# A change to a kernel

A Trainium2 kernel in Tile. Each change is traced through the code before it is run; then its result is given, and at the end why.

## The inputs

From the reference program:

~~~python
kernel_name = 'mk_flamingo_gated_d1_seqx_r8_f94d82'
~~~

The reference program's inputs, by name, type and shape:

~~~text
x: float32 [64, 128, 128]
ctx_1024: float32 [64, 77, 128]
g_xattn: float32 [1]
g_ffn: float32 [1]
L0_xattn_Wk: float32 [128, 128]
L0_xattn_Wq: float32 [128, 128]
L0_xattn_Wv: float32 [128, 128]
L0_ffn_sim_matrix: float32 [128, 16]
L0_ffn_gates: float32 [16]
L0_ffn_q_proj: float32 [16, 128, 128]
L0_ffn_k_proj: float32 [16, 128, 128]
L0_ffn_v_proj: float32 [16, 128, 128]
L0_ffn_o_proj: float32 [16, 128, 128]
~~~

## The kernel

This version passes the check below. Parts that the changes do not touch are left out, as marked.

~~~python
import math
import numpy as np
from contextlib import ExitStack
import concourse.bass as bass
import concourse.tile as tile
from concourse import mybir
from concourse.masks import make_identity
from concourse._compat import with_exitstack
F32 = mybir.dt.float32
BF16 = mybir.dt.bfloat16
I32 = mybir.dt.int32
AF = mybir.ActivationFunctionType
ALU = mybir.AluOpType
AX = mybir.AxisListType
LN_EPS = 1e-5
NORM_EPS = 1e-12
@with_exitstack
def gated_xattn_moe_kernel(
    ctx: ExitStack,
    tc: tile.TileContext,
    x: bass.AP,
    cx: bass.AP,
# ... lines 23 to 34 left out
):
    nc = tc.nc
    B, T, C = x.shape
    S = cx.shape[1]
    E = sim.shape[1]
    P = 128
    assert T == P and C == P and S <= P
    G = 4
    NG = B // G
    NT = G * T
    RB = 8
    assert RB * E == P
    PAIRS = [
# ... lines 48 to 56 left out
    NPAIR = len(PAIRS)
    NTILE = B * T // P
    NFIX = 2 * NTILE
    NMORE = 104
    HALF = NTILE // 2
    SPARE = HALF - 1
    def grown(k):
        if k == 0:
            return 0, 0
        spread = 6 + 0.3 * k
        return max(0, math.ceil(1.44 * k - spread)), math.floor(1.44 * k + spread)
    def tiles_at(j):
        at = [t for t in range(HALF) if grown(t)[0] <= j < grown(t + 1)[1]]
        for k in range(HALF, 0, -1):
            if NMORE - grown(k)[1] <= j < NMORE - grown(k - 1)[0]:
                at.append(NTILE - k)
        if grown(HALF)[0] <= j < NMORE - grown(HALF)[0]:
            at.append(SPARE)
        return min(at), max(at)
    assert sorted(PAIRS) == [(a, b) for a in range(E) for b in range(a + 1, E)]
    NI = 256
    LIFT = 1024.0
    assert LIFT > G * T
    NOFF = 5
    NB = 16
    assert NFIX + NMORE <= NI and NFIX == P
    ROW = C + E
    SROW = ROW + 8
    SCALE = 1.0 / math.sqrt(C)
    LATER = mybir.DependencyInfo(mybir.DependencyClass.NoSync, mybir.DependencyReason.DATA)
    FP16 = mybir.dt.float16
    SYNC = mybir.DependencyInfo(mybir.DependencyClass.Sync, mybir.DependencyReason.DATA)
    IN_RANGE = "made on the chip from counts that add up to the number of tokens"
    const = ctx.enter_context(tc.tile_pool(name="const", bufs=1))
    dram = ctx.enter_context(tc.tile_pool(name="dram", bufs=1, space=bass.MemoryType.DRAM))
    xrow = dram.tile([B * T, ROW], F32, tag="xrow", name="xrow")
    qkvrow = dram.tile([B * T, 3 * C], F32, tag="qkvrow", name="qkvrow")
    orow = dram.tile([B * T, C], F32, tag="orow", name="orow")
    ident = const.tile([P, P], F32, tag="ident", name="ident")
    make_identity(nc, ident)
    WST = 4 * C
    w_all = const.tile([P, E, WST], F32, tag="w_all", name="w_all")
    w_flat = w_all.rearrange("p e c -> p (e c)")
    SLOT = {"q": 0, "k": 1, "v": 2, "o": 3}
    def proj(n, e):
        return w_all[:, e, SLOT[n] * C : (SLOT[n] + 1) * C]
    tg_x = const.tile([P, 1], F32, tag="tg_x", name="tg_x")
    tg_f = const.tile([P, 1], F32, tag="tg_f", name="tg_f")
    std = const.tile([P, B], F32, tag="std", name="std")
    flag = const.tile([1, 1], I32, tag="flag", name="flag")
    def softmax(small, psc, ex, n, scale=None, many=G, scaled=False):
        nm = small.tile([P, G], F32, tag="nm", name=f"nm_{n}")[:, :many]
        nc.vector.tensor_reduce(nm, psc, AX.X, ALU.max, negate=True)
        if scale is None and not scaled:
            nc.vector.tensor_scalar_mul(nm, nm, SCALE)
        elif scale is not None:
            nc.vector.tensor_mul(nm, nm, scale)
        sums = small.tile([P, G], F32, tag="sums", name=f"sums_{n}")[:, :many]
        for j in range(many):
            nc.scalar.activation(
# ... lines 117 to 119 left out
                bias=nm[:, j : j + 1],
                scale=scale[:, j : j + 1] if scale is not None else 1.0 if scaled else SCALE,
                accum_out=sums[:, j : j + 1],
            )
        return sums
    def transposed(bank, pool, src, rows, cols, tag, n, copy=None, many=G, later=None):
        pt = bank(f"pt_{tag}_{n}")
        for j in range(many):
# ... lines 128 to 132 left out
            if later is not None and j == 0:
                tc.add_manual_dep(made.ins, later.ins.name, LATER, reason="between stages")
        dst = pool.tile([cols, G * rows], F32, tag=tag, name=f"{tag}_{n}")
        (copy or nc.scalar.copy)(dst[:, : many * rows], pt[:cols, : many * rows])
        return dst
    def between(bank, n, old, kind):
        unused = bank("unused")
        for k in range(n):
            new = nc.tensor.matmul(unused[:, :P], ident, ident, start=True, stop=True)
            if k == 0:
                tc.add_manual_dep(new.ins, old.ins.name, kind, reason="between stages")
            else:
                tc.add_manual_dep(new.ins, done.ins.name, LATER, reason="between stages")
            done = new
        return done
    def by_batch(rows, b0, n, lo, hi):
        return rows[b0 * T : (b0 + n) * T, lo:hi].rearrange("(b t) c -> t b c", t=T)
    def in_steps(streams, at_once=1):
        running, step = [], 0
        while streams or running:
            for _ in range(at_once if step == 0 else 1):
                if streams:
                    running.append(streams.pop(0))
            for s in list(running):
                if next(s, "done") == "done":
                    running.remove(s)
            step += 1
    @with_exitstack
    def first_stage(ctx, keep, begun):
        con = ctx.enter_context(tc.tile_pool(name="con_a", bufs=1))
        io = ctx.enter_context(tc.tile_pool(name="io", bufs=8))
        rows = ctx.enter_context(tc.tile_pool(name="rows", bufs=5))
        work = ctx.enter_context(tc.tile_pool(name="work", bufs=3))
        small = ctx.enter_context(tc.tile_pool(name="small", bufs=6))
        route_p = ctx.enter_context(tc.tile_pool(name="route", bufs=2))
        ps = ctx.enter_context(tc.tile_pool(name="ps_a", bufs=8, space=bass.MemoryType.PSUM))
        def c(tag, shape, dtype=F32):
            return con.tile(shape, dtype, tag=tag, name=tag)
        def bank(name, dtype=F32):
            return ps.tile([P, 512 if dtype == F32 else 1024], dtype, tag="tmp", name=name)
        def iota(name, shape, pattern, base, mult, dtype=F32):
            raw = c(f"{name}_i", shape, I32)
            nc.gpsimd.iota(raw, pattern=pattern, base=base, channel_multiplier=mult)
            done = c(name, shape, dtype)
            nc.gpsimd.tensor_copy(done, raw)
            return done
        def load(g):
            xt = io.tile([P, G, ROW], F32, tag="xt", name=f"xt_{g}")
            nc.sync.dma_start(xt[:, :, 0:C], x[g * G : (g + 1) * G].rearrange("b t c -> t b c"))
            ct = io.tile([S, G, C], F32, tag="ct", bufs=4, name=f"ct_{g}")
            nc.sync.dma_start(ct, cx[g * G : (g + 1) * G].rearrange("b s c -> s b c"))
            return xt, ct
# ... lines 185 to 194 left out
        mhalf = c("mhalf", [P, 2 * RB])
        nc.gpsimd.memset(mhalf, -0.5)
        ones = c("ones", [P, P])
        nc.gpsimd.memset(ones, 1.0)
        centre = c("centre", [P, P])
        nc.vector.tensor_scalar(centre, ident, -1.0 / C, None, ALU.add)
        minus1 = c("minus1", [P, 1])
        nc.gpsimd.memset(minus1, -1.0)
        nc.scalar.activation(gate_sb, gate_sb, AF.Sigmoid)
        nc.scalar.activation(tg_x, tg_x, AF.Tanh)
# ... lines 205 to 221 left out
        nc.vector.tensor_scalar_max(sim_rn, pn[:, 0:E], NORM_EPS * NORM_EPS)
        nc.gpsimd.tensor_tensor(sim_rn, sim_rn, mhalf, ALU.pow)
        nc.vector.tensor_mul(sim_sq, sim_sb, sim_rn)
        nc.tensor.matmul(pn[:, E : 2 * E], centre, sim_sq, start=True, stop=True)
# ... lines 226 to 230 left out
        for k in range(3):
            nc.gpsimd.tensor_copy(keys[k][:, :, S:], sn[:, None, :].to_broadcast([P, G, E]))
        def routing_constants():
            rank = iota("rank", [P, E], [[-1, E]], E, 0)
            identb = c("identb", [P, P], BF16)
            nc.gpsimd.tensor_copy(identb, ident)
            onesb = c("onesb", [P, P], BF16)
            nc.gpsimd.memset(onesb, 1.0)
            below = keep.tile([P, P], F32, tag="below", name="below")
            nc.gpsimd.affine_select(
                below,
                ones,
# ... lines 243 to 248 left out
            belowb = keep.tile([P, P], BF16, tag="belowb", name="belowb")
            nc.gpsimd.tensor_copy(belowb, below)
            made["below"] = below
            made["lifted"] = c("lifted", [P, P], BF16)
# ... lines 253 to 256 left out
        def pair_constants():
# ... lines 258 to 264 left out
            member = keep.tile([NPAIR, E], BF16, tag="member", name="member")
# ... lines 266 to 276 left out
            for t in range(NTILE):
                table[[t, NTILE + t], 0] = t + 1
                table[[t, NTILE + t], 1] = NFIX - 2 - 3 * t + (0 if t < HALF else NFIX + NMORE)
                k = t + 1 if t < HALF else NTILE - t
                lo, hi = grown(k)
                table[t, 2:] = -2 * k - (lo + hi) / 2, ((hi - lo) / 2 + 0.25) ** 2
            table[NTILE, 2:] = -NFIX - NMORE / 2, (NMORE / 2 + 0.25) ** 2
            spread = keep.tile([NTILE, 3 * NTILE + 1], BF16, tag="spread", name="spread")
            limits = const.tile([P, 4], F32, tag="limits", name="limits")
# ... lines 286 to 290 left out
            rest = (SPARE * C, SPARE * 3 * C, SPARE * SROW, 0, SPARE * SROW + ROW)
            last = np.zeros((P, 1))
            last[:NOFF, 0] = rest
            rounds = np.repeat(T * NB * np.arange(B // NB)[None, :] - 1, P, 0)
            wide = np.concatenate([tok + T * (b % NB) + 1, t0, t0 + T, rounds, last], 1)
            facts = const.tile([P, wide.shape[1]], F32, tag="facts", name="facts")
            whole = np.repeat(np.concatenate([np.arange(P) - (P / 2 - 0.5), T * np.arange(NTILE)])[None, :], P, 0)
            whole_h = keep.tile([P, P + NTILE], FP16, tag="whole", name="whole")
# ... lines 299 to 311 left out
            items_b = const.tile([P, more.shape[1]], BF16, tag="items_b", name="items_b")
# ... lines 313 to 316 left out
        within = keep.tile([P, B], F32, tag="within", name="within")
        pairT = keep.tile([NPAIR, B * T], BF16, tag="pairT", name="pairT")
        in_group = keep.tile([NPAIR, NG], F32, tag="in_group", name="in_group")
        before = keep.tile([NPAIR, NG + 1], F32, tag="before", name="before")
        nc.gpsimd.memset(before[:, 0:1], 0.0)
        active = keep.tile([P, B], F32, tag="active", name="active")
        def statistics(st, src):
            for j in range(G):
                nc.vector.bn_stats(st[:, j, :], src[:, j, 0:C])
        def variance(st, n, nb, more=0.0):
            d, cv = (
                small.tile([P, RB], F32, tag=t, name=f"{t}_{n}")[:, 0:nb] for t in ("apart", "cv")
            )
            st = st[:, 0:nb, :]
            nc.vector.tensor_tensor(d, st[:, :, 1], st[:, :, 4], ALU.subtract)
            nc.vector.tensor_tensor(cv, st[:, :, 2], st[:, :, 5], ALU.add)
            nc.vector.scalar_tensor_tensor(d, d, C / 4.0, d, ALU.mult, ALU.mult)
            nc.vector.scalar_tensor_tensor(cv, cv, more, d, ALU.add, ALU.add)
            return cv
        def centre_weights(e):
            pc = bank(f"pc_{e}")
            at = w_all[:, e, 0 : 3 * C]
            nc.tensor.matmul(pc[:, : 3 * C], centre, at, start=True, stop=True)
            nc.scalar.copy(at, pc[:, : 3 * C])
        made = {"pairs": pair_constants()}
        WEIGHTS_AT = {3: ("q", q_proj), 5: ("k", k_proj), 7: ("v", v_proj), 9: ("o", o_proj)}
        unit_of = [(g // 2, g % 2, 2) for g in range(NG - 2)]
        unit_of += [(NG // 2 - 1, 0, 1), (NG // 2, 0, 1)]
        def group(g):
# ... lines 346 to 357 left out
            if h == 0:
                st = small.tile([P, RB, nc.vector.BN_STATS_DIM], F32, tag="st", name=f"st_x_{u}")
# ... lines 360 to 363 left out
            if h == 0:
                if n > 1:
                    statistics(st[:, G:nb, :], loaded[g + 1][0])
                rs_u = variance(st, f"x_{u}", nb, C * LN_EPS)
                nc.gpsimd.tensor_tensor(rs_u, rs_u, mhalf[:, 0:nb], ALU.pow)
                made[u] = (
                    rows.tile([P, RB, ROW], F32, tag="xr", name=f"xr_{u}"),
                    small.tile([P, RB, nc.vector.BN_STATS_DIM], F32, tag="st2", name=f"st2_{u}"),
# ... lines 372 to 380 left out
            vals = work.tile([S, G, ROW], F32, tag="vals", bufs=5, name=f"vals_{g}")
# ... lines 382 to 403 left out
            ex = work.tile([P, G, S], F32, tag="ex", name=f"ex_{g}")
# ... lines 405 to 408 left out
            gsum = small.tile([P, G], F32, tag="gsum", name=f"gsum_{g}")
# ... lines 410 to 441 left out
            rstd, rn, var, big = (
                small.tile([P, RB], F32, tag=t, name=f"{t}_{u}")[:, 0:nb]
# ... lines 444 to 446 left out
            nc.vector.scalar_tensor_tensor(big, var, NORM_EPS * NORM_EPS, cv, ALU.mult, ALU.max)
            nc.gpsimd.tensor_tensor(rn, big, mhalf[:, 0:nb], ALU.pow)
            yield
            yield
            rank, identb, onesb, belowb = made["route"]
            full = [P, nb, E]
            def t3(tag, dtype=F32):
                return route_p.tile([P, RB, E], dtype, tag=tag, name=f"{tag}_{u}")[:, 0:nb, :]
            def t2(tag):
                return route_p.tile([P, RB], F32, tag=tag, name=f"{tag}_{u}")[:, 0:nb]
            def over_experts(a):
                return a[:, :, None].to_broadcast(full)
            def over_batches(a):
                return a[:, None, :].to_broadcast(full)
            lg = t3("lg")
            read = nc.vector.tensor_tensor(lg, xr[:, :, C:ROW], over_experts(rn), ALU.mult)
            tc.add_manual_dep(read.ins, made["att"].ins.name, LATER, reason="power takes long")
            power = nc.gpsimd.tensor_tensor(rstd, var, mhalf[:, 0:nb], ALU.pow)
            tc.add_manual_dep(power.ins, read.ins.name, SYNC, reason="wanted later")
            nc.gpsimd.tensor_tensor(std[:, b_u : b_u + nb], var, rstd, ALU.mult)
            nc.vector.tensor_tensor(lg, lg, over_batches(gate_sb), ALU.subtract)
            w = t3("w")
# ... lines 469 to 472 left out
            for i in range(2):
# ... lines 474 to 483 left out
                nc.vector.tensor_tensor(one, over_batches(rank), over_experts(first), ALU.is_equal)
                picked.append(one)
                if i == 0:
                    left = t3("left")
# ... lines 488 to 494 left out
            twoT = work.tile([P, P], BF16, tag="twoT", name=f"twoT_{u}")[: nb * E, :]
# ... lines 496 to 510 left out
            at = work.tile([P, RB, NPAIR], BF16, tag="at", bufs=2, name=f"at_{u}")
            for k in range(n):
# ... lines 513 to 538 left out
                )
                nc.gpsimd.tensor_tensor(
                    before[:, gg + 1 : gg + 2],
                    before[:, gg : gg + 1],
# ... lines 543 to 562 left out
        most = small.tile([P, 1], F32, tag="most", name="most")
# ... lines 564 to 566 left out
        most1 = keep.tile([1, 1], F32, tag="most1", name="most1")
# ... lines 568 to 572 left out
    def belowb_of(made):
        return made["route"][3]
    @with_exitstack
    def order(ctx, begun, place_i, source, ahead):
        within, pairT, before, belowb, below, keep = (
            begun[n] for n in ("within", "pairT", "before", "belowb", "below", "keep")
        )
# ... lines 580 to 583 left out
        sp = ctx.enter_context(tc.tile_pool(name="order", bufs=1))
        ps = ctx.enter_context(tc.tile_pool(name="ps_o", bufs=1, space=bass.MemoryType.PSUM))
        def t(tag, shape, dtype=F32):
            return keep.tile(shape, dtype, tag=tag, name=tag)
        def bank(tag):
            return ps.tile([P, 512], F32, tag=tag, name=tag)
        MID, COARSE = P / 2 - 0.5, 1.5 * 2.0**30
# ... lines 591 to 627 left out
        nc.vector.tensor_tensor(place, place, pp2[:, :, 0], ALU.add)
        nc.vector.tensor_scalar(hi, place, COARSE, None, ALU.add)
        nc.vector.tensor_scalar(hi, hi, COARSE, None, ALU.subtract)
        nc.vector.tensor_tensor(lo, place, hi, ALU.subtract)
        met = const.tile([P, E], F32, tag="met", name="met")
        metT = t("metT", [E, P], BF16)
        nc.vector.tensor_scalar(met, pe[:, 0:E], 0.0, None, ALU.is_gt)
        nc.vector.tensor_scalar(metT, pe[:E, E : E + P], 0.0, None, ALU.is_gt)
        n_met, n_met_b = t("n_met", [NTILE, 1]), t("n_met_b", [NTILE, 1], BF16)
        nc.vector.tensor_reduce(n_met, met[:NTILE, :], AX.X, ALU.add)
        nc.vector.tensor_copy(n_met_b, n_met)
        pr = bank("pr")
        nc.tensor.matmul(pr[:, 0:E], metT, belowb[:E, :E], start=True, stop=True)
        nc.tensor.matmul(pr[:, E : E + 1], spread[:, :P], n_met_b, start=True, stop=True)
        nc.tensor.matmul(
            pr[: NTILE + 1, E + 1 : E + 2], spread[:, P:], n_met_b, start=True, stop=True
        )
        S1 = NTILE + 1
        odd, odd_b = t("odd", [S1, 1]), t("odd_b", [S1, 1], BF16)
        nc.vector.tensor_tensor(odd, pr[:S1, E + 1 : E + 2], limits[:S1, 2:3], ALU.add)
        nc.vector.tensor_tensor(odd, odd, odd, ALU.mult)
        nc.vector.tensor_tensor(odd_b, odd, limits[:S1, 3:4], ALU.is_gt)
        nc.tensor.matmul(
            pe[0:1, E + P : E + P + 1], odd_b, items_b[:S1, 0:1], start=True, stop=True
        )
        many = t("many", [1, 1])
        nc.vector.tensor_scalar(
            many, pe[0:1, E + P : E + P + 1], 0.5, float(E), ALU.is_gt, ALU.mult
        )
        nc.vector.tensor_tensor(flag, many, begun["most1"], ALU.add)
        pi = bank("pi")[:, : B // NB * NTILE].rearrange("p (r k) -> p r k", k=NTILE)
        at_lo = sp.tile([P, B, P], FP16, tag="at_lo", name="at_lo")
        at_hi = sp.tile([P, B, NTILE], FP16, tag="at_hi", name="at_hi")
        at_id = sp.tile([P, B, NTILE], FP16, tag="at_id", name="at_id")
        K = 8
        for b0 in range(0, B, K):
            r = slice(b0, b0 + K)
            nc.vector.tensor_tensor(
                at_hi[:, r, :],
                colh[:, None, :].to_broadcast([P, K, NTILE]),
                hi[:, r, None].to_broadcast([P, K, NTILE]),
                ALU.is_equal,
            )
            nc.vector.tensor_tensor(
                at_lo[:, r, :],
                col[:, None, :].to_broadcast([P, K, P]),
                lo[:, r, None].to_broadcast([P, K, P]),
                ALU.is_equal,
            )
            for b in range(b0, b0 + K):
                nc.scalar.mul(at_id[:, b, :], at_hi[:, b, :], ids[:, b : b + 1])
                last = nc.tensor.matmul(
                    pi[:, b // NB, :],
                    at_lo[:, b, :],
                    at_id[:, b, :],
                    start=(b % NB == 0),
                    stop=(b % NB == NB - 1),
                )
        between(lambda _: bank("po"), 8, last, LATER)
        R = [P, B // NB, NTILE]
        whose, found = t("whose", R), t("found", [P, NTILE])
        nc.vector.scalar_tensor_tensor(
            whose, pi, 0.0, rounds[:, :, None].to_broadcast(R), ALU.is_gt, ALU.mult
        )
        nc.vector.tensor_tensor(whose, whose, pi, ALU.add)
        nc.vector.tensor_reduce(found, whose.rearrange("p r k -> p k r"), AX.X, ALU.add)
        nc.vector.tensor_copy(source, found)
        nc.vector.tensor_scalar(place_i, place, MID, None, ALU.add)
        nc.vector.tensor_copy(ahead, pr[:, 0 : E + 1])
        begun.update(met=met)
    def list_items(sp, bank, ahead, met, limits, facts, items_b, items):
        def t(tag, shape, dtype=F32):
            return sp.tile(shape, dtype, tag=tag, name=tag)
        rest_off = facts[:NOFF, 3 * B + B // NB :]
        H = E // 2
        shift, later, nth2 = t("shift", [P, 1]), t("later", [P, E]), t("nth2", [P, E])
        nc.vector.tensor_tensor(shift, ahead[:, E : E + 1], limits[:, 1:2], ALU.add)
        nc.vector.tensor_scalar(later, ahead[:, 0:E], 1.0 - NTILE, shift, ALU.mult, ALU.add)
        nc.vector.scalar_tensor_tensor(nth2, ahead[:, 0:E], 1.5, later, ALU.is_gt, ALU.mult)
        nc.vector.scalar_tensor_tensor(
            nth2, ahead[:, 0:E], float(NTILE), nth2, ALU.mult, ALU.add
        )
        nth = t("nth", [P, H])
        for half in range(2):
            r = slice(half * NTILE, (half + 1) * NTILE)
            nc.vector.scalar_tensor_tensor(
                nth[r, :],
                nth2[r, :].rearrange("p (k h) -> p k h", h=2)[:, :, half],
                limits[r, 0:1],
                met[r, :].rearrange("p (k h) -> p k h", h=2)[:, :, half],
                ALU.add,
                ALU.mult,
            )
        parts = items_b[:, NI:].rearrange("p (i k o) -> p i k o", i=3, k=H)
        pf = bank("pf")
        for k in range(H):
            is_nth = sp.tile([P, NI], BF16, tag="is_nth", bufs=3, name=f"is_nth_{k}")
            nc.vector.tensor_scalar(
                is_nth, items_b[:, :NI], nth[:, k : k + 1], None, ALU.is_equal
            )
            for i in range(3):
                nc.tensor.matmul(
                    pf[:NOFF, :NI],
                    parts[:, i, k, :],
                    is_nth,
                    start=(k == 0 and i == 0),
                    stop=(k == H - 1 and i == 2),
                )
        nc.vector.tensor_scalar(items, pf[:NOFF, :NI], rest_off, None, ALU.add)
    LOADS = 8
    class Offsets:
        def __init__(self, engine, items, row, first, step=0, start=0, beyond=0):
            self.engine, self.items, self.row, self.first = engine, items, row, first
            self.step, self.start, self.end = step, start, start + beyond
            self.most = (E - 1) * WST if row == 3 else (NTILE - 1) * step + self.end
        def of(self, i):
            if i % LOADS == 0:
                at = self.first + i
                _, self.values = nc.values_load_multi_w_load_instructions(
                    self.items[self.row : self.row + 1, at : at + LOADS],
                    engines=(self.engine.engine,),
                    min_val=0,
                    max_val=self.most,
                    skip_runtime_bounds_check_because=IN_RANGE,
                )
            return self.values[i % LOADS]
        def tile_of(self, i):
            lo, hi = tiles_at(i) if self.first == NFIX else (i, i)
            return nc.s_assert_within(
                self.of(i),
                lo * self.step + self.start,
                hi * self.step + self.end,
                skip_runtime_bounds_check_because=IN_RANGE,
            )
    def in_turn(ready, fixed, more, store, writes, ahead):
        firsts = list(range(NTILE)) if writes else []
        if writes:
            adds = [(t, 1) for t in range(NTILE)]
        else:
            adds = [(0, 0)]
            for t in range(NTILE):
                adds += [(t + 1, 0)] * (t + 1 < NTILE) + [(t, 1)]
        j = known = stored = 0
        last, shared, run = (-1, -1), True, 0
        def do(lo, hi, is_shared, item):
            nonlocal known, last, shared, run
            while known < min(hi + ahead, NTILE):
                ready(known)
                known += 1
            item()
            last, shared, run = (lo, hi), is_shared, 0 if is_shared else run + 1
        while firsts or adds or j < NMORE:
            lo, hi = tiles_at(j) if j < NMORE else (NTILE, NTILE)
            free = lambda x, y: y < last[0] or x > last[1]
            may_share = j < NMORE and not (firsts and firsts[0] <= hi)
            may_add = adds and adds[0][0] < lo
            may_write = firsts and firsts[0] <= hi + 6
            early = j == 0 and adds[0][0] < (firsts[0] - 1 if writes else 3)
            late = may_add and lo >= HALF and adds[0][0] + 2 < lo and run == 1
            choices = [
                (late and free(adds[0][0], adds[0][0]), "add"),
                (early and not writes, "add"),
                (may_share and not shared and free(lo, hi), "share"),
                (may_add and free(adds[0][0], adds[0][0]), "add"),
                (early and free(adds[0][0], adds[0][0]), "add"),
                (may_write and free(firsts[0], firsts[0]), "write"),
                (may_share, "share"),
                (bool(firsts), "write"),
                (True, "add"),
            ]
            kind = next(what for ok, what in choices if ok)
            if kind == "share":
                do(lo, hi, True, lambda: more(j))
                j += 1
            elif kind == "write":
                t = firsts.pop(0)
                do(t, t, False, lambda: fixed(t, 0))
            else:
                t, k = adds.pop(0)
                do(t, t, False, lambda: fixed(t, k))
            done = tiles_at(j)[0] if j < NMORE else NTILE
            done = min([done] + [t for t, _ in adds])
            while stored < done:
                store(stored)
                stored += 1
        assert stored == NTILE
    def apart(made, new):
        for old in made:
            tc.declare_no_dep(new.ins, old.ins, reason="other rows")
        made.append(new)
    def behind(read, written):
        for s in written:
            tc.add_manual_dep(read.ins, s.ins.name, SYNC, reason="rows from all over")
    @with_exitstack
    def project(ctx, source, items, given, xg, acc):
        xt_pool = ctx.enter_context(tc.tile_pool(name="xt_b", bufs=1))
        slots = ctx.enter_context(tc.tile_pool(name="slots", bufs=8))
        ps = ctx.enter_context(tc.tile_pool(name="ps_b", bufs=8, space=bass.MemoryType.PSUM))
        xT = xt_pool.tile([P, NTILE * P], F32, tag="xT", name="xT")
        nc.vector.memset(xg.rearrange("p (t c) -> p t c", c=SROW)[:, :, ROW:], 0.0)
        def fetch(t):
            nc.gpsimd.indirect_dma_start(
                xg[:, t * SROW : t * SROW + ROW],
                None,
                xrow,
                bass.IndirectOffsetOnAxis(ap=source[:, t : t + 1], axis=0),
            )
        def ready(t):
            pt = ps.tile([P, 512], F32, tag="tmp", name=f"ptx_{t}")
            nc.tensor.transpose(pt[:, :P], xg[:, t * SROW : t * SROW + C], ident)
            nc.scalar.copy(xT[:, t * P : (t + 1) * P], pt[:, :P])
        made = []
        def store(t):
            apart(
                made,
                nc.gpsimd.indirect_dma_start(
                    qkvrow,
                    bass.IndirectOffsetOnAxis(ap=source[:, t : t + 1], axis=0),
                    acc[:, t * 3 * C : (t + 1) * 3 * C],
                    None,
                ),
            )
            if t + LEAD < NTILE:
                fetch(t + LEAD)
        at_x = Offsets(nc.scalar, items, 0, NFIX, P)
        at_acc = Offsets(nc.vector, items, 1, NFIX, 3 * C)
        at_w = [Offsets(nc.tensor, items, 3, first) for first in (0, NTILE, NFIX)]
        at_s = [Offsets(nc.vector, items, 4, first, SROW, C, E) for first in (0, NTILE, NFIX)]
        LEAD = 36
        for t in range(LEAD):
            fetch(t)
        def bank(name):
            return ps.tile([P, 512], F32, tag="tmp", name=name)
        list_items(xt_pool, bank, *given, items)
        def weighted(name, slot, w, s, there, add):
            py = ps.tile([P, 512], F32, tag="tmp", name=name)
            products.append(nc.tensor.matmul(
                py[:, : 3 * C], slot, w_flat[:, bass.ds(w, 3 * C)], start=True, stop=True
            ))
            scale = xg[:, bass.ds(s, 1)]
            if add:
                nc.vector.scalar_tensor_tensor(
                    there, py[:, : 3 * C], scale, there, ALU.mult, ALU.add
                )
            else:
                nc.vector.tensor_scalar(there, py[:, : 3 * C], scale, None, ALU.mult)
        def fixed(t, k):
            weighted(
                f"py_{t}_{k}",
                xT[:, t * P : (t + 1) * P],
                at_w[k].of(t),
                at_s[k].tile_of(t),
                acc[:, t * 3 * C : (t + 1) * 3 * C],
                k > 0,
            )
        def more(i):
            slot = slots.tile([P, P], F32, tag="slot", name=f"slot_{i}")
            nc.scalar.copy(slot, xT[:, bass.ds(at_x.tile_of(i), P)])
            there = acc[:, bass.ds(at_acc.tile_of(i), 3 * C)]
            weighted(f"pm_{i}", slot, at_w[2].of(i), at_s[2].tile_of(i), there, True)
        products = []
        in_turn(ready, fixed, more, store, True, 3)
        return made, products[-1]
    @with_exitstack
    def attend(ctx, place_i, stored, last_product, acc):
        io = ctx.enter_context(tc.tile_pool(name="io_c", bufs=5))
        work = ctx.enter_context(tc.tile_pool(name="work_c", bufs=3))
        small = ctx.enter_context(tc.tile_pool(name="small_c", bufs=4))
        ps = ctx.enter_context(tc.tile_pool(name="ps_c", bufs=8, space=bass.MemoryType.PSUM))
        def bank(name):
            return ps.tile([P, 512], F32, tag="tmp", name=name)
        sizes = [1, 1, 2] + [G] * (NG - 1)
        assert sum(sizes) == B
        starts = [sum(sizes[:g]) for g in range(len(sizes))]
        def load(g):
            b0, n = starts[g], sizes[g]
            qkv = acc[:, b0 * 3 * C : (b0 + n) * 3 * C].rearrange("p (b c) -> p b c", b=n)
            queue = nc.scalar if g == 1 else nc.sync
            behind(queue.dma_start(qkv, by_batch(qkvrow, b0, n, 0, 3 * C)), stored)
            return qkv
        loaded = {g: load(g) for g in range(5)}
        made = []
        idle = between(bank, 42, last_product, LATER)
        def group(g):
            b0, n = starts[g], sizes[g]
            qkv = loaded.pop(g)
            if g + 5 < len(sizes):
                loaded[g + 5] = load(g + 5)
            scale = lambda to, at: nc.scalar.mul(to, at, SCALE)
            qT = transposed(
                bank, work, qkv[:, :, 0:C], P, C, "qT", g, copy=scale, many=n,
                later=idle if g == 0 else None,
            )
            kT = transposed(
                bank, work, qkv[:, :, C : 2 * C], P, C, "kT", g, copy=nc.vector.tensor_copy, many=n
            )
            yield
            psc = bank(f"psc2_{g}").rearrange("p (b s) -> p b s", s=P)[:, :n, :]
            for j in range(n):
                nc.tensor.matmul(
                    psc[:, j, :],
                    qT[:, j * P : (j + 1) * P],
                    kT[:, j * P : (j + 1) * P],
                    start=True,
                    stop=True,
                )
            ex = work.tile([P, G, T], F32, tag="ex2", name=f"ex2_{g}")[:, :n, :]
            sums = softmax(small, psc, ex, f"f_{g}", many=n, scaled=True)
            yield
            gsum = small.tile([P, G], F32, tag="gsum2", name=f"gsum2_{g}")[:, :n]
            nc.vector.reciprocal(gsum, sums)
            nc.vector.scalar_tensor_tensor(
                gsum, gsum, tg_f, std[:, b0 : b0 + n], ALU.mult, ALU.mult
            )
            exT = transposed(bank, work, ex, P, P, "ex2T", g, many=n)
            yield
            po = bank(f"po_{g}").rearrange("p (b c) -> p b c", c=C)[:, :n, :]
            for j in range(n):
                nc.tensor.matmul(
                    po[:, j, :],
                    exT[:, j * P : (j + 1) * P],
                    qkv[:, j, 2 * C : 3 * C],
                    start=True,
                    stop=True,
                )
            o = io.tile([P, G, C], F32, tag="o", name=f"o_{g}")
            nc.vector.tensor_tensor(
                o[:, :n, :], po, gsum[:, :, None].to_broadcast([P, n, C]), ALU.mult
            )
            for j in range(n):
                b = b0 + j
                apart(
                    made,
                    nc.gpsimd.indirect_dma_start(
                        orow,
                        bass.IndirectOffsetOnAxis(ap=place_i[:, b : b + 1], axis=0),
                        o[:, j, :],
                        None,
                    ),
                )
        in_steps([group(g) for g in range(len(sizes))], 2)
        return made
    @with_exitstack
    def output(ctx, source, items, xg, scattered, acc):
        io = ctx.enter_context(tc.tile_pool(name="io_d", bufs=6))
        slots = ctx.enter_context(tc.tile_pool(name="slots_d", bufs=8))
        ps = ctx.enter_context(tc.tile_pool(name="ps_d", bufs=8, space=bass.MemoryType.PSUM))
        oT = acc[:, : NTILE * P]
        rows_out = out.rearrange("b t c -> (b t) c")
        sizes = {0: 1, 1: 1, 2: 2}
        sizes.update({t: G for t in range(G, NTILE, G)})
        def bank(name):
            return ps.tile([P, 512], F32, tag="tmp", name=name)
        idle = between(bank, 18, scattered[-4], SYNC)
        def fetch(t):
            n = sizes[t]
            og = io.tile([P, G, C], F32, tag="og", name=f"og_{t}")[:, :n, :]
            queue = nc.scalar if t == 1 else nc.sync
            behind(queue.dma_start(og, by_batch(orow, t, n, 0, C)), scattered)
            pt = bank(f"pto_{t}")
            for j in range(n):
                new = nc.tensor.transpose(pt[:, j * P : (j + 1) * P], og[:, j, :], ident)
                if t == 0:
                    tc.add_manual_dep(new.ins, idle.ins.name, LATER, reason="between stages")
            nc.scalar.copy(oT[:, t * P : (t + n) * P], pt[:, : n * P])
        made = []
        def store(t):
            apart(
                made,
                nc.gpsimd.indirect_dma_start(
                    rows_out,
                    bass.IndirectOffsetOnAxis(ap=source[:, t : t + 1], axis=0),
                    xg[:, t * SROW : t * SROW + C],
                    None,
                ),
            )
        at_x = Offsets(nc.scalar, items, 0, NFIX, P)
        at_acc = Offsets(nc.vector, items, 2, NFIX, SROW)
        at_w = [Offsets(nc.tensor, items, 3, first) for first in (0, NTILE, NFIX)]
        at_s = [Offsets(nc.vector, items, 4, first, SROW, C, E) for first in (0, NTILE, NFIX)]
        def ready(t):
            if t in sizes:
                fetch(t)
        def weighted(name, slot, w, s, there):
            py = ps.tile([P, 512], F32, tag="tmp", name=name)
            nc.tensor.matmul(
                py[:, :C], slot, w_flat[:, 3 * C :][:, bass.ds(w, C)], start=True, stop=True
            )
            scale = xg[:, bass.ds(s, 1)]
            nc.vector.scalar_tensor_tensor(there, py[:, :C], scale, there, ALU.mult, ALU.add)
        def fixed(t, k):
            there = xg[:, t * SROW : t * SROW + C]
            weighted(
                f"pz_{t}_{k}", oT[:, t * P : (t + 1) * P], at_w[k].of(t), at_s[k].tile_of(t), there
            )
        def more(i):
            slot = slots.tile([P, P], F32, tag="slot", name=f"slot_{i}")
            nc.scalar.copy(slot, oT[:, bass.ds(at_x.tile_of(i), P)])
            there = xg[:, bass.ds(at_acc.tile_of(i), C)]
            weighted(f"pn_{i}", slot, at_w[2].of(i), at_s[2].tile_of(i), there)
        in_turn(ready, fixed, more, store, False, 3)
    @with_exitstack
    def dense(ctx):
        io = ctx.enter_context(tc.tile_pool(name="io_f", bufs=2))
        work = ctx.enter_context(tc.tile_pool(name="work_f", bufs=1))
        small = ctx.enter_context(tc.tile_pool(name="small_f", bufs=2))
        scaled = ctx.enter_context(tc.tile_pool(name="scaled", bufs=4))
        wide = ctx.enter_context(tc.tile_pool(name="wide", bufs=1))
        rows = ctx.enter_context(
            tc.tile_pool(name="rows_f", bufs=2, space=bass.MemoryType.DRAM)
        )
        ps_acc = ctx.enter_context(
            tc.tile_pool(name="ps_acc", bufs=4, space=bass.MemoryType.PSUM)
        )
        ps = ctx.enter_context(tc.tile_pool(name="ps_f", bufs=4, space=bass.MemoryType.PSUM))
        def bank(name):
            return ps.tile([P, 512], F32, tag="tmp", name=name)
        for g in range(NG):
            xw = io.tile([P, G, ROW], F32, tag="xw", name=f"xw_{g}")
            nc.sync.dma_start(xw, by_batch(xrow, g * G, G, 0, ROW))
            x1 = xw[:, :, 0:C]
            xT = transposed(bank, work, xw[:, :, 0:C], P, C, "xTd", g)
            wT = transposed(bank, work, xw[:, :, C:ROW], P, E, "wTd", g)
            row = rows.tile([E, NT], F32, tag="row", name=f"row_{g}")
            nc.sync.dma_start(row, wT)
            wb = wide.tile([P, E, NT], F32, tag="wb", name=f"wb_{g}")
            for e0 in range(0, E, 4):
                nc.sync.dma_start(
                    wb[:, e0 : e0 + 4, :], row[e0 : e0 + 4, :].partition_broadcast(P)
                )
            acc = {n: ps_acc.tile([P, NT], F32, tag="acc", name=f"acc_{n}_{g}") for n in "qkv"}
            for e in range(E):
                xs = scaled.tile([P, NT], F32, tag="xs", name=f"xs_{g}_{e}")
# ... lines 1061 to 1066 left out
            for n in "qkv":
                qkvT[n] = work.tile([P, G, T], F32, tag=f"{n}Td", name=f"{n}Td_{g}")
# ... lines 1069 to 1075 left out
            ex = work.tile([P, G, T], F32, tag="ex3", name=f"ex3_{g}")
            sums = softmax(small, psc, ex, f"d_{g}")
            gsum = small.tile([P, G], F32, tag="gsum3", name=f"gsum3_{g}")
# ... lines 1079 to 1092 left out
            oT = work.tile([P, NT], F32, tag="oTd", name=f"oTd_{g}")
            nc.scalar.copy(oT, po)
            acc_o = ps_acc.tile([P, NT], F32, tag="acc", name=f"acc_o_{g}")
            for e in range(E):
                zs = scaled.tile([P, NT], F32, tag="xs", name=f"zs_{g}_{e}")
# ... lines 1098 to 1101 left out
            yT = work.tile([P, G, T], F32, tag="yTd", name=f"yTd_{g}")
# ... lines 1103 to 1116 left out
    place_i = const.tile([P, B], I32, tag="place_i", name="place_i")
    source = const.tile([P, NTILE], I32, tag="source", name="source")
    items = const.tile([NOFF, NI], I32, tag="items", name="items")
    ahead = const.tile([P, E + 1], F32, tag="ahead", name="ahead")
    begun = {}
    with tc.tile_pool(name="keep_a", bufs=1) as keep:
        first_stage(keep, begun)
        acc_pool = ctx.enter_context(tc.tile_pool(name="acc", bufs=1, side="right"))
        acc = acc_pool.tile([P, NTILE * 3 * C], F32, tag="acc", name="acc")
        order(begun, place_i, source, ahead)
        most_active = nc.values_load(
            flag[0:1, 0:1],
            min_val=0,
            max_val=2 * E,
            skip_runtime_bounds_check_because="a count of experts, and E",
        )
    with tc.If(most_active < 3) as sparse:
        with tc.tile_pool(name="ordered", bufs=1) as ordered:
            xg = ordered.tile([P, NTILE * SROW], F32, tag="xg", name="xg")
# ... lines 1136 to 1142 left out
_INS = [
# ... lines 1144 to 1157 left out
_OUTS = [((64, 128, 128), "float32")]
def kernel(**inputs):
# ... lines 1160 to 1166 left out
    for name in _INS:
        a = _np.ascontiguousarray(inputs[name])
        arrays[f"in_{name}_dram"] = a
        args.append(nc.dram_tensor(f"in_{name}_dram", a.shape, _mybir.dt.from_np(a.dtype), kind="ExternalInput").ap())
    for i, (shape, dtype) in enumerate(_OUTS):
        dt = _mybir.dt.from_np(_np.dtype(dtype))
        args.append(nc.dram_tensor(f"out_{i}_dram", shape, dt, kind="ExternalOutput").ap())
# ... lines 1174 to 1179 left out
~~~

## The check

Each version is built for the chip and then run in the instruction-level simulator with its race detector on. The run must end, and the outputs must be finite and agree with the reference within bounds. A version can fail by a data race, a semaphore race, a deadlock, NaN or inf, wrong values, a read of memory that it has not written, or a refusal by the build. The simulator fills memory that was never written with NaN and refuses most reads of bytes that still belong to an earlier tile. Tile gives a tile its slot at its first write; tiles of one tag take their slots in the order in which the code first writes them, while other ready work may be reordered; a deadlock over slots is found when the kernel is built.

## Change 1, to the kernel above

~~~diff
--- before.py
+++ after.py
@@ -825,13 +825,20 @@
         ps = ctx.enter_context(tc.tile_pool(name="ps_b", bufs=8, space=bass.MemoryType.PSUM))
         xT = xt_pool.tile([P, NTILE * P], F32, tag="xT", name="xT")
         nc.vector.memset(xg.rearrange("p (t c) -> p t c", c=SROW)[:, :, ROW:], 0.0)
+        sent = []
+        def in_order(new, last=None):
+            kind = "gather" if last is None else "store"
+            if sent and sent[-1][0] != kind:
+                tc.add_manual_dep(new.ins, sent[-1][1].ins.name, LATER, reason="order of POOL")
+            sent.append((kind, new))
+            return new
         def fetch(t):
-            nc.gpsimd.indirect_dma_start(
+            in_order(nc.gpsimd.indirect_dma_start(
                 xg[:, t * SROW : t * SROW + ROW],
                 None,
                 xrow,
                 bass.IndirectOffsetOnAxis(ap=source[:, t : t + 1], axis=0),
-            )
+            ))
         def ready(t):
             pt = ps.tile([P, 512], F32, tag="tmp", name=f"ptx_{t}")
             nc.tensor.transpose(pt[:, :P], xg[:, t * SROW : t * SROW + C], ident)
@@ -840,12 +847,12 @@
         def store(t):
             apart(
                 made,
-                nc.gpsimd.indirect_dma_start(
+                in_order(nc.gpsimd.indirect_dma_start(
                     qkvrow,
                     bass.IndirectOffsetOnAxis(ap=source[:, t : t + 1], axis=0),
                     acc[:, t * 3 * C : (t + 1) * 3 * C],
                     None,
-                ),
+                ), t),
             )
             if t + LEAD < NTILE:
                 fetch(t + LEAD)
@@ -853,7 +860,7 @@
         at_acc = Offsets(nc.vector, items, 1, NFIX, 3 * C)
         at_w = [Offsets(nc.tensor, items, 3, first) for first in (0, NTILE, NFIX)]
         at_s = [Offsets(nc.vector, items, 4, first, SROW, C, E) for first in (0, NTILE, NFIX)]
-        LEAD = 36
+        LEAD = 28
         for t in range(LEAD):
             fetch(t)
         def bank(name):
~~~

### Trace

1. The hunks in the diff's order.
   - Hunk 1 adds the list `sent` and the helper `in_order`. The helper puts a `LATER` (NoSync) edge on the POOL DMA just traced, towards the previous one, when the kind changes. It also wraps the gather in `fetch`, which writes `xg[:, t*SROW : t*SROW+ROW]`.
   - Hunk 2 wraps the scatter in `store` (reads `acc` tile t and `source`, writes `qkvrow`) and passes `t` as `last`.
   - Hunk 3 changes `LEAD` from 36 to 28. This moves the trace point of gathers 28 to 35 from before `list_items` into `store(0)` to `store(7)`. No pool, tag, shape or bank changes.

2. Kind test. `fetch` calls `in_order(new)`, so `last is None` gives "gather". `store(t)` passes `t`. For t=0, `0 is None` is false, so it gives "store". `in_order` returns `new`, so `apart(made, ...)` still gets the instruction and `made` holds stores only. `LATER` is defined above, and the call form matches `tc.add_manual_dep(new.ins, old.ins.name, LATER, ...)` in `between`. Legal.

3. Edges by hand. Gathers 0..27 add none. Store 0 points to gather 27. If a second store follows only after `fetch(28)`, gather 28 points to store 0, store 1 to gather 28, and so on up to gather 63 after store 35 (35+28=63). Stores 36..63 have no gather between them, so only the first transition had an edge. All edges point to earlier traced instructions on the same engine.

4. Can these edges close a cycle? Store s waits for the writers of `acc` tile s traced before it. Those need `xT`, hence gathers traced before them. Gather s+28 now also waits in issue order for store s. An instruction traced before store s that reads what gather s+28 writes would only add a backward wait. So every edge runs backward in trace order. PSUM and `slot` tiles are also first written in code order, and each is last read before the next of its tag is written, so no slot wait points forward. What is left is step 5.

5. Is `fetch(u)` always traced before `ready(u)`? If not, `transpose(pt, xg[...])` reads `xg` bytes never written. The fetched count is `stored + 28`; the demand is `known`. The condition is known <= stored + 28. `do` raises `known` to `hi + 3`: for a share hi is `tiles_at(j)[1]`, for a write of tile t it is t, and `may_write` allows t <= hi+6. So known <= hi + 9. (The final fallback write needs no other choice; it is looked at in step 9.)

6. Constants: NTILE=64, HALF=32, SPARE=31, NMORE=104, `grown(k)` = (ceil(1.14k-6), floor(1.74k+6)), with grown(32)=(31,61).
   - j=0: tiles (0,5).
   - j=15: lo from 1.74(t+1)>=10, t=5; hi from 1.14t<=21, t=18.
   - j=30: lo=14, hi=31.
   - j=43: lo=21, hi=32.
   - j=60: lo=31 (floor(61.68)=61>60), hi from 1.74k>=38, k=22, tile 42.
   - j=72: lo=31, because SPARE holds for 31<=j<73; hi from floor(1.74k+6)>=32, k=15 (32.1), tile 49.
   - j=73: lo=32, hi=49. j=74: lo=33, hi=50.
   The widest gap is 18, at j=72.

7. First trips. firsts=[0..], adds=[0..]: writes 0 and 1, then early adds alternate with writes (add 0 once firsts[0]=2, since 0<1). When firsts[0]=6 a share is possible, with adds[0] about 4 or 5. `stored` stays 0 while lo is 0. Known is 9 at the first share and at most 15 while lo is 0, against 28. From j=0 to 15 there is about one write per share, so firsts reaches about 22, known 24 or 25, stored about 5, limit 33. From 15 to 30 the adds take about 0.58 of the turns, so writes fall back to being forced by `firsts[0] <= hi`, giving firsts[0]=32 at j=30. Known is about 34 and stored at least 12, limit 40. Even the crude bound hi+9=40 meets that limit.

8. Middle trips. An add may lag lo: after a share over (lo,hi), `free` rejects tile lo, so the add comes one or two turns later. j=43: lo 21, firsts at most 38, known at most 41, limit at least 19+28=47. j=60: hi=42, crude known 51, stored at least 29, limit 57. From j=60 to 72 lo stays 31, so adds through tile 30 finish and stored=31, while every other turn is a write. Starting from firsts near 44, it may reach the cap t=hi+6=55. Then known=min(58,64)=58 against 31+28=59. `ready(57)` is traced while `fetch(58)` has already been traced. Margin: one tile.
   j=73: after share 72, last=(31,49), so add 31 is not free and a write may come, with t at most 55; known stays 58. After share 73, j=74, hi=50, last=(32,49): add 31 is free and precedes any write in `choices`, so stored becomes 32 and the limit 60, before tile 56 can be written (known 59). Even without that add, 59 equals the limit.
   j=76: hi=51, crude known 60, limit at least 60 as stored is at least 32 after adds at 74 and 75. j=78: hi=52, known 61, stored about 35, limit 63.

9. Last trips. At j=83 lo=41, hi=55, known at most 64, limit well over 64. At j=97 hi=63 forces the remaining writes; lo=53, and all gathers were traced once stored reached 36. At j=104 no write is left, since sharing j=103 needed firsts beyond 63. So `ready(u)` never precedes `fetch(u)`.

10. Do other `xg` reads outrun the gathers? `weighted` reads `xg[:, bass.ds(s, 1)]` with `tile_of` bounds up to hi*SROW+C+E. At j=72 hi=49, and a fixed item reads at most tile 55, both below the 59 fetched. Columns from ROW on come from the `memset`, traced first.

11. Could a NoSync edge hide a real dependence? A gather touches `xrow`, `source` (read) and `xg`; a store touches `acc`, `source` (read) and `qkvrow`. The pair shares only reads, so no needed wait is replaced. The Trainium skill's "DMA: Bandwidth & Descriptors" says completion is not ordered by queue and only the semaphore shows landing. No consumer leans on the new edge: the transposes wait on the gather's data, and `behind(..., stored)` still adds SYNC on every store. `declare_no_dep` pairs stores only.

12. Does a moved gather gain a hazard? Gather 28 writes `xg` tile 28, which `ready(28)` and its scales read later. Reads over a bounded or even whole-tile range traced earlier only add backward waits. `output` fetches inside its own `ready` and does not use `LEAD`.

13. Weighing: the riskiest access is the transpose in `ready(57)` around j=72, where 58 tiles are needed and 59 are fetched. It is closed by `firsts[0] <= hi + 6` with `while known < min(hi + ahead, NTILE)`. The edges all run backward. The forecast is that the version passes; what remains is the thin margin in the hand-run schedule.

Verdict before the run: it passes the check (chance of passing: 88 in 100).

### Result

The version passed the check. It also gave the right result on a Trainium2 chip.

## Why change 1 passed

A near version read memory that it had not written, or went out of bounds:

~~~text
RuntimeError: Attempt to read data for sbuf tensor xg_2594 (id: 490) accessed memory that's potentially conflicting with
  - at_lo_2416 (line 659, id: 485)
~~~

From that version to this one:

~~~diff
--- before.py
+++ after.py
@@ -861,5 +861,5 @@
         at_w = [Offsets(nc.tensor, items, 3, first) for first in (0, NTILE, NFIX)]
         at_s = [Offsets(nc.vector, items, 4, first, SROW, C, E) for first in (0, NTILE, NFIX)]
-        LEAD = 24
+        LEAD = 28
         for t in range(LEAD):
             fetch(t)
~~~

`ready(u)` transposes `xg` tile u, so `fetch(u)` must be traced first. Fetches traced number `stored + LEAD`; readies traced number `known`. The rule comes from the code: `known` must never exceed `stored + LEAD`.

The tightest stretch is j=60 to 72. There `tiles_at(j)[0]` is 31, so `stored` stops at 31, while nearly every turn after a share is a write. The cap `firsts[0] <= hi + 6` gives tile 55 at hi=49, and `known < min(hi + ahead, NTILE)` takes `known` to at most 58. `LEAD = 28` has traced 59 fetches, one more than that bound. Once `stored` passes 31, the limit grows ahead of the writes.

The near version differs only in `LEAD = 24`, which gives 31+24=55 fetches there. A write of tile 53 already asks for 56. The transpose is then traced before its gather, so nothing orders it behind that gather, and those bytes of `xg` still belong to an earlier tile. The message says this: a read of `xg_2594` meets bytes of `at_lo_2416`. It does not name the reading instruction; the read of the scale `xg[:, bass.ds(s, 1)]` in `weighted` near tile 55 is likely.

The new NoSync edges all point to earlier traced DMAs, and no slot wait points forward (step 4), so they close no cycle.

The trace in hindsight. The forecast was right. Steps 5 and 8 decided it: 58 tiles needed against 59 fetched, with `stored` at 31. The same count gives 55 for `LEAD = 24`, which agrees with the near version's message. The result settles the doubt over the thin margin, which step 8 reached from an estimated "firsts near 44" and a cap rather than a full run of `in_turn`. It also settles that the issue-order edges of steps 3 and 4 build without deadlock. No step rested on left-out lines.

To carry over. When a prefetch distance is cut and later fetches are issued from the retiring step, compare the largest count consumed with the count retired plus the distance at the point where retiring stalls, not only at the start. Here that is `known` against `stored + LEAD` while `tiles_at` keeps its lower bound at 31.
